# A change to a kernel

A Trainium2 kernel in Tile. Each change is traced through the code before it is run; then its result is given, and at the end why.

## The kernel

This version passes the check below.

~~~python
from contextlib import ExitStack
import concourse.bass as bass
import concourse.tile as tile
from concourse import mybir
from concourse._compat import with_exitstack
F32 = mybir.dt.float32
AF = mybir.ActivationFunctionType
ALU = mybir.AluOpType
PSUM = bass.MemoryType.PSUM
P = 128
HALF = 512
STEPS = 5
EPS = 1e-5
SQ = 32
NSQ = P // SQ
W3A, W3B, W4A, W4B, W5A, W5B, U3, U5, WG = range(9)
B3, B4, B5, BU3, BU5 = range(5)
R11, R21, R22, T1, T2, T3, T4 = range(7)
S1, S2, S4 = range(3)
LIGHT, ANY, BLOCK = range(3)
PLACES = (2, 3, 5, 6, 7)
UNITS = ((0, 0), (1, 1), (0, 1), (1, 0))
@with_exitstack
def tile_two_gnn_layers(
    ctx: ExitStack,
    tc: tile.TileContext,
    x: bass.AP,
    adjT: bass.AP,
    weights: bass.AP,
    biases: bass.AP,
    gbias: bass.AP,
    out: bass.AP,
):
    nc = tc.nc
    pin = tc.keep_in_program_order
    B, N, D = x.shape
    NC = N // P
    NH = N // HALF
    CH = HALF // P
    lo, hi = bass.ts(0, HALF), bass.ts(1, HALF)
    const = ctx.enter_context(tc.tile_pool(name="const", bufs=1))
    pre = ctx.enter_context(tc.tile_pool(name="pre", bufs=4))
    nat = ctx.enter_context(tc.tile_pool(name="nat", bufs=4))
    flip = ctx.enter_context(tc.tile_pool(name="flip", bufs=2))
    sums = ctx.enter_context(tc.tile_pool(name="sums", bufs=3))
    tr = ctx.enter_context(tc.tile_pool(name="tr", bufs=6))
    agg = ctx.enter_context(tc.tile_pool(name="agg", bufs=4))
    work = ctx.enter_context(tc.tile_pool(name="work", bufs=4))
    small = ctx.enter_context(tc.tile_pool(name="small", bufs=2))
    dram = ctx.enter_context(tc.tile_pool(name="dram", bufs=1, space=bass.MemoryType.DRAM))
    ps_m = ctx.enter_context(tc.tile_pool(name="ps_m", bufs=3, space=PSUM))
    ps_g = ctx.enter_context(tc.tile_pool(name="ps_g", bufs=5, space=PSUM))
    def dma(out, in_):
        pin(nc.sync.dma_start(out=out, in_=in_))
    def load_x(b):
        xt = pre.tile([P, NC, D], F32, tag="xt", name=f"xt_{b}")
        dma(xt, x[b].rearrange("(p c) d -> p c d", c=NC))
        return xt
    xts = {b: load_x(b) for b in range(2)}
    adj_op = const.tile([P, 7, CH, HALF], F32, tag="adj", name="adj_op")
    r12 = [agg.tile([P, 2, HALF], F32, tag="mT", name=f"r12_{i}") for i in range(2)]
    for slot, kh in ((R11, 0), (R21, 1)):
        dma(adj_op[:, slot], adjT[:, bass.ts(kh, CH), 0:HALF])
    for i in range(2):
        dma(r12[i], adjT[:, bass.ts(i, 2), HALF:N])
    dma(adj_op[:, R22], adjT[:, bass.ts(1, CH), HALF:N])
    for b in range(2, 4):
        xts[b] = load_x(b)
    gb = const.tile([P, D], F32, tag="gb", name="gb")
    dma(gb, gbias.to_broadcast([P, D]))
    w_sb = const.tile([P, 9, D], F32, tag="w", name="w_sb")
    dma(w_sb, weights)
    b_sb = const.tile([P, 5], F32, tag="b", name="b_sb")
    dma(b_sb, biases)
    mhalf = const.tile([P, NC], F32, tag="mhalf", name="mhalf")
    pin(nc.gpsimd.memset(mhalf, -0.5))
    def adj_sums(slots):
        for c in slots:
            pin(nc.vector.tensor_sub(adj_op[:, T1, c], r12[c // 2][:, c % 2], adj_op[:, R11, c]))
            pin(nc.vector.tensor_sub(adj_op[:, T2, c], adj_op[:, R22, c], adj_op[:, T1, c]))
            pin(nc.vector.tensor_sub(adj_op[:, T3, c], adj_op[:, R22, c], r12[c // 2][:, c % 2]))
            pin(nc.vector.tensor_sub(adj_op[:, T4, c], adj_op[:, R21, c], adj_op[:, T2, c]))
    bsum = const.tile([P, 3], F32, tag="bsum", name="bsum")
    def weight_sums():
        for wa, wb in ((W3A, W3B), (W4A, W4B), (W5A, W5B)):
            pin(nc.vector.tensor_add(w_sb[:, wa, :], w_sb[:, wa, :], w_sb[:, wb, :]))
        pin(nc.vector.tensor_sub(w_sb[:, W3A, :], w_sb[:, W3A, :], w_sb[:, W4A, :]))
        for i, (ba, bb) in enumerate(((B3, BU3), (B4, BU3), (B5, BU5))):
            pin(nc.vector.tensor_add(bsum[:, i : i + 1], b_sb[:, ba : ba + 1], b_sb[:, bb : bb + 1]))
    def normalize(dst, src, nm, then):
        stats, mv, ve, rstd, nmr = {}, {}, {}, {}, {}
        def statistics(i, cs):
            if i not in stats:
                stats[i] = small.tile([P, NC, 6], F32, tag="stats", name=f"stats_{nm}{i}")
            for c in cs:
                pin(nc.vector.bn_stats(stats[i][:, c, :], src[i][:, c, :]))
        def scales(i):
            mv[i] = small.tile([P, NC, 2], F32, tag="mv", name=f"mv_{nm}{i}")
            for c in range(NC):
                pin(nc.vector.bn_aggr(mv[i][:, c, :], stats[i][:, c, :]))
            ve[i] = small.tile([P, NC], F32, tag="ve", name=f"ve_{nm}{i}")
            pin(nc.vector.tensor_scalar_add(ve[i], mv[i][:, :, 1], EPS))
            rstd[i] = small.tile([P, NC], F32, tag="rstd", name=f"rstd_{nm}{i}")
            pin(nc.gpsimd.tensor_tensor(rstd[i], ve[i], mhalf, ALU.pow))
        def shift(i):
            nmr[i] = small.tile([P, NC], F32, tag="nmr", name=f"nmr_{nm}{i}")
            pin(
                nc.vector.scalar_tensor_tensor(
                    nmr[i], mv[i][:, :, 0], -1.0, rstd[i], ALU.mult, ALU.mult
                )
            )
        def relu(i):
            for c in range(NC):
                pin(
                    nc.scalar.activation(
                        dst[i][:, :, c],
                        src[i][:, c, :],
                        AF.Relu,
                        bias=nmr[i][:, c : c + 1],
                        scale=rstd[i][:, c : c + 1],
                    )
                )
        first, second = range(CH), range(CH, NC)
        yield ANY
        statistics(0, range(NC))
        yield ANY
        scales(0)
        statistics(1, first)
        yield ANY
        shift(0)
        statistics(1, second)
        scales(1)
        relu(0)
        then(0)
        yield ANY
        shift(1)
        relu(1)
        then(1)
    def pair_sums(hN, nm):
        s = sums.tile([P, 3, D, CH], F32, tag="s", name=f"s_{nm}")
        (l11, l12), (l21, l22) = [(h[:, :, 0:CH], h[:, :, CH:NC]) for h in hN]
        pin(nc.vector.tensor_add(s[:, S1], l21, l22))
        pin(nc.vector.tensor_sub(s[:, S2], s[:, S1], l11))
        def others():
            pin(nc.vector.tensor_sub(l21, l11, l21))
            pin(nc.vector.tensor_sub(s[:, S4], l12, s[:, S2]))
        return s, others
    def product(bank, left, right, start=True):
        for c in range(CH):
            pin(
                nc.tensor.matmul(
                    bank,
                    left[:, :, c],
                    right[c],
                    start=start and c == 0,
                    stop=c == CH - 1,
                    skip_group_check=True,
                )
            )
    def operand(slot):
        return [adj_op[:, slot, c] for c in range(CH)]
    def quadrants(hN):
        return [(h[:, :, 0:CH], h[:, :, CH:NC]) for h in hN]
    def transposed_pair(nm):
        return [agg.tile([P, N], F32, tag="mT", name=f"mT_{nm}_{i}") for i in range(2)]
    def aggregate(hN, s, nm, place):
        def bank(k):
            return ps_m.tile([P, HALF], F32, tag="pm", name=f"pm{k}_{nm}")
        def kept(k, src):
            t = agg.tile([P, HALF], F32, tag=f"k{k}", name=f"{k}_{nm}", bufs=1)
            pin(nc.scalar.copy(t, src))
            return t
        (l11, l12), (s3, l22) = quadrants(hN)
        mT = transposed_pair(nm)
        a = bank("a")
        product(a, l11, operand(R11))
        p1 = kept("p1", a)
        place(1)
        b = bank("b")
        product(b, l12, operand(R21))
        pin(nc.vector.tensor_add(mT[0][:, lo], b, p1))
        place(2)
        product(a, s[:, S2], operand(T2), start=False)
        u2 = kept("u2", a)
        place(3)
        c = bank("c")
        product(c, s[:, S1], operand(T1))
        p5 = kept("p5", c)
        place(4)
        product(a, s3, operand(T3), start=False)
        pin(nc.vector.tensor_add(mT[1][:, hi], a, p5))
        place(5)
        product(c, s[:, S4], operand(R22), start=False)
        pin(nc.vector.tensor_add(mT[0][:, hi], c, u2))
        place(6)
        product(a, l22, operand(T4), start=False)
        pin(nc.scalar.copy(mT[1][:, lo], a))
        place(7)
        return mT
    def aggregate_plainly(hN, nm, place):
        (l11, l12), (l21, l22) = quadrants(hN)
        mT = transposed_pair(nm)
        r12_op = [r12[c // 2][:, c % 2] for c in range(CH)]
        k = 0
        for cols, upper, lower in ((lo, operand(R11), operand(R21)), (hi, r12_op, operand(R22))):
            banks = [ps_g.tile([P, HALF], F32, tag="pg", name=f"pq_{nm}_{i}_{k}") for i in range(2)]
            for right, lefts in ((upper, (l11, l21)), (lower, (l12, l22))):
                for i in range(2):
                    product(banks[i], lefts[i], right, start=right is upper)
                    if right is lower:
                        pin(nc.scalar.copy(mT[i][:, cols], banks[i]))
                    k += 1
                    place(k)
        return mT
    def scratch_for(kind, nm):
        scratch = dram.tile([P, N], F32, tag=f"{kind}_{nm}", name=f"{kind}_{nm}")
        return scratch, scratch.rearrange("(a y) (k f) -> k y a f", a=NSQ, k=NSQ)
    def by_blocks(hN, k):
        return hN[bass.ts(k, SQ)].rearrange("y (a e) j -> y a (e j)", e=SQ)
    def natural_tile(nm, tag="hN"):
        return nat.tile([P, D, NC], F32, tag=tag, name=f"{tag}_{nm}")
    def natural_from(hT, nm):
        stored = []
        for i in range(2):
            sq = flip.tile([P, NSQ, SQ, NC], F32, tag="sq", name=f"sq_{nm}_{i}")
            for nh in range(NH):
                js = bass.ts(nh, CH)
                pin(
                    nc.vector.transpose(
                        sq[:, :, :, js].rearrange("p k e j -> p j k e"),
                        hT[i][:, bass.ts(nh, HALF)].rearrange("p (j k e) -> p j k e", j=CH, k=NSQ),
                    )
                )
            scratch, blocks = scratch_for("fn", f"{nm}_{i}")
            dma(scratch, sq.rearrange("p k e j -> p (k e j)"))
            stored.append(blocks)
        hN = []
        for i in range(2):
            h = natural_tile(f"{nm}_{i}")
            for k in range(NSQ):
                dma(by_blocks(h, k), stored[i][k])
            hN.append(h)
        return hN
    def transposed_from(scratch, nm):
        sq = flip.tile([P, NSQ, SQ, NC], F32, tag="sq", name=f"sqt_{nm}")
        dma(sq.rearrange("p k e j -> p (k e j)"), scratch)
        hT = tr.tile([P, N], F32, tag="hT", name=f"hT_{nm}")
        def squares():
            for nh in range(NH):
                js = bass.ts(nh, CH)
                pin(
                    nc.vector.transpose(
                        hT[:, bass.ts(nh, HALF)].rearrange("p (j k e) -> p j k e", j=CH, k=NSQ),
                        sq[:, :, :, js].rearrange("p k e j -> p j k e"),
                    )
                )
        return hT, squares
    parked = {}
    x1s = {}
    def prelude(pair, kept=None):
        both = (2 * pair, 2 * pair + 1)
        first = pair == 0
        for b in both:
            if b not in xts:
                xts[b] = load_x(b)
        xt = [xts.pop(b) for b in both]
        yield LIGHT
        h0 = [natural_tile(f"a{b}", "hP") for b in both]
        def add_bias(i):
            for c in range(NC):
                pin(nc.gpsimd.tensor_add(xt[i][:, c, :], xt[i][:, c, :], gb))
        yield from normalize(h0, xt, f"a{pair}", add_bias)
        if not first:
            yield ANY
            s, others = pair_sums(h0, f"a{pair}")
            yield ANY
            others()
        yield BLOCK
        if first:
            aT = aggregate_plainly(h0, f"a{pair}", place)
        else:
            aT = aggregate(h0, s, f"a{pair}", place if kept is not None else lambda k: None)
        for units in (UNITS[:2], UNITS[2:]):
            yield ANY
            for i, g in units:
                pt = ps_g.tile([P, CH, D], F32, tag="pg", name=f"po_{both[i]}_{g}")
                for j in range(CH):
                    pin(
                        nc.tensor.matmul(
                            pt[:, j, :],
                            aT[i][:, bass.ts(g * CH + j, P)],
                            w_sb[:, WG, :],
                            start=True,
                            stop=True,
                        )
                    )
                half = xt[i][:, bass.ts(g, CH), :]
                pin(nc.vector.tensor_add(half, pt, half))
        for i, b in enumerate(both):
            x1s[b] = dram.tile([P, NC, D], F32, tag=f"x1d_{b}", name=f"x1d_{b}")
        hN = [natural_tile(f"b{b}", "hP") for b in both]
        parked[pair] = []
        def park(i):
            scratch, blocks = scratch_for("ft", f"{both[i]}")
            for k in range(NSQ):
                dma(blocks[k], by_blocks(hN[i], k))
            dma(x1s[both[i]], xt[i])
            parked[pair].append((scratch, blocks))
        yield from normalize(hN, xt, f"b{pair}", park)
        if kept is not None:
            kept[pair] = hN
    background = {"gen": None, "kind": None}
    todo = []
    def proceed():
        background["kind"] = next(background["gen"], None)
    def preludes(first):
        for pair in range(first, B // 2):
            yield from prelude(pair)
    fixed = {}
    def place(k):
        if k in fixed:
            for piece in fixed.pop(k):
                piece()
        elif k in (5, 6) and todo:
            todo.pop(0)()
        elif background["kind"] == LIGHT or (background["kind"] == ANY and k in PLACES):
            proceed()
    def put(k, piece):
        fixed.setdefault(k, []).append(piece)
    def gates(mT, hT, nm):
        def view(t, u):
            return t[u[0]][:, bass.ts(u[1], HALF)]
        def add(bank, w, moving, start, stop):
            pin(
                nc.tensor.matmul(
                    bank, w_sb[:, w, :], moving, start=start, stop=stop, skip_group_check=True
                )
            )
        banks, rh, z = {}, {}, {}
        for u in UNITS:
            tag = f"{nm}_{u[0]}{u[1]}"
            pg = ps_g.tile([P, HALF], F32, tag="pg", name=f"pr_{tag}")
            add(pg, W4A, view(mT, u), True, False)
            add(pg, U3, view(hT, u), False, True)
            r = work.tile([P, HALF], F32, tag="r", name=f"r_{tag}")
            pin(nc.scalar.activation(r, pg, AF.Sigmoid, bias=bsum[:, 1:2]))
            pin(nc.vector.tensor_mul(r, r, view(hT, u)))
            banks[u], rh[u] = pg, r
        for u in UNITS:
            add(banks[u], W3A, view(mT, u), False, True)
            t = work.tile([P, HALF], F32, tag="z", name=f"z_{nm}_{u[0]}{u[1]}")
            pin(nc.scalar.activation(t, banks[u], AF.Sigmoid, bias=bsum[:, 0:1]))
            z[u] = t
        for u in UNITS:
            tag = f"{nm}_{u[0]}{u[1]}"
            pg = ps_g.tile([P, HALF], F32, tag="pg", name=f"pv_{tag}")
            add(pg, W5A, view(mT, u), True, False)
            add(pg, U5, rh[u], False, True)
            hv = work.tile([P, HALF], F32, tag="hv", name=f"hv_{tag}", bufs=3)
            pin(nc.scalar.activation(hv, pg, AF.Tanh, bias=bsum[:, 2:3]))
            h = view(hT, u)
            pin(nc.vector.tensor_sub(hv, hv, h))
            pin(nc.vector.tensor_mul(hv, hv, z[u]))
            pin(nc.vector.tensor_add(h, h, hv))
    pairs = B // 2
    kept = {}
    one, two = prelude(0, kept), prelude(1, kept)
    def run(gen, n):
        for _ in range(n):
            next(gen, None)
    def later(gen, n=1):
        return lambda: run(gen, n)
    state = {}
    def sums_of(i):
        st = state[i]
        st["s"], others = pair_sums(st["hN"], st["nm"])
        others()
    def begin(i, pair, hN):
        state[i] = {"pair": pair, "step": 0, "hN": hN, "nm": f"b{pair}"}
    def transposes(i, pair):
        both = [transposed_from(parked[pair][k][0], f"{2 * pair + k}") for k in range(2)]
        state[i]["next hT"] = [hT for hT, _ in both]
        return [squares for _, squares in both]
    def start_first():
        begin(0, 0, kept[0])
        sums_of(0)
        for k, piece in enumerate(transposes(0, 0)):
            put(3 + k, piece)
    def start_second():
        begin(1, 1, kept[1])
        sums_of(1)
    run(one, 6)
    put(1, lambda: adj_sums(range(0, 2)))
    put(2, lambda: adj_sums(range(2, 4)))
    put(4, later(two, 3))
    put(5, later(two, 2))
    put(6, later(two, 1))
    put(8, later(two, 2))
    run(one, 1)
    put(1, later(one, 3))
    put(2, later(one, 1))
    put(3, later(one, 1))
    put(5, later(one, 1))
    put(7, start_first)
    run(two, 1)
    weight_sums()
    def step(i):
        st = state[i]
        pair, n = st["pair"], st["step"]
        nm = f"{pair}_{n}"
        if n == 0:
            hT = st["hT"] = st.pop("next hT")
        last = n == STEPS - 1
        follower = pair + 2
        if last and follower < pairs:
            for k, piece in enumerate(transposes(i, follower)):
                put(2 + k, piece)
            new = [natural_tile(f"{follower}_{k}", "hP") for k in range(2)]
            for k in range(2):
                for q in range(NSQ):
                    dma(by_blocks(new[k], q), parked[follower][k][1][q])
        hT = st["hT"]
        mT = aggregate(st["hN"], st["s"], nm, place)
        gates(mT, hT, nm)
        hN = natural_from(hT, nm)
        st["step"] += 1
        st["hN"], st["nm"] = hN, nm
        if not last:
            put(7, lambda: sums_of(i))
            return
        for k in range(2):
            todo.append(output(2 * pair + k, hN[k]))
        if follower < pairs:
            nxt = st["next hT"]
            begin(i, follower, new)
            state[i]["next hT"] = nxt
            put(7, lambda: sums_of(i))
        else:
            st["pair"] = None
    def output(b, h):
        x1 = pre.tile([P, NC, D], F32, tag="xt", name=f"x1_{b}")
        dma(x1, x1s[b])
        def piece():
            view = x1.rearrange("p j d -> p d j")
            pin(nc.vector.tensor_add(view, view, h))
            dma(out[b].rearrange("(p c) d -> p c d", c=NC), x1)
        return piece
    def between():
        if background["kind"] == BLOCK:
            proceed()
    put(1, later(two, 3))
    put(2, later(two, 1))
    put(5, later(two, 1))
    put(6, later(two, 1))
    put(7, start_second)
    step(0)
    for k, piece in enumerate(transposes(1, 1)):
        put(2 + k, piece)
    background["gen"] = preludes(2)
    proceed()
    step(1)
    while any(st["pair"] is not None for st in state.values()):
        for i in range(2):
            if state[i]["pair"] is not None:
                between()
                step(i)
    for piece in todo:
        piece()
def kernel(**inputs):
    import numpy as np
    import concourse.bacc as bacc
    from concourse.bass_utils import run_bass_kernel_spmd
    def at(name):
        return np.asarray(inputs[name])
    B, N, D = at("x").shape
    nch = N // P
    adj = at("adj").reshape(P, nch, P, nch)
    mats = []
    for name in ("L1_gnn_w3_w", "L1_gnn_w4_w", "L1_gnn_w5_w"):
        w = at(name)
        mats += [w[:, :D].T, w[:, D:].T]
    mats += [at("L1_gnn_u3_w").T, at("L1_gnn_u5_w").T, at("L0_gnn_weight")]
    cols = [at(f"L1_gnn_{n}_b") for n in ("w3", "w4", "w5", "u3", "u5")]
    laid = {
        "x": at("x"),
        "adjT": adj.transpose(2, 3, 1, 0).reshape(P, nch, N),
        "weights": np.stack(mats, axis=1),
        "biases": np.stack(cols, axis=1),
        "gbias": at("L0_gnn_bias").reshape(1, D),
    }
    nc = bacc.Bacc("TRN2", target_bir_lowering=False, num_devices=1)
    arrays, args = {}, []
    for name, a in laid.items():
        a = np.ascontiguousarray(a)
        arrays[f"in_{name}_dram"] = a
        args.append(nc.dram_tensor(f"in_{name}_dram", a.shape, mybir.dt.from_np(a.dtype), kind="ExternalInput").ap())
    args.append(nc.dram_tensor("out_0_dram", (B, N, D), F32, kind="ExternalOutput").ap())
    with tile.TileContext(nc) as tc:
        tile_two_gnn_layers(tc, *args)
    r = run_bass_kernel_spmd(nc, [arrays], core_ids=[0])
    return r.results[0]["out_0_dram"]
~~~

## The check

Each version is built for the chip and then run in the instruction-level simulator with its race detector on. The run must end, and the outputs must be finite and agree with the reference within bounds. A version can fail by a data race, a semaphore race, a deadlock, NaN or inf, wrong values, a read of memory that it has not written, or a refusal by the build. The simulator fills memory that was never written with NaN and refuses most reads of bytes that still belong to an earlier tile. Tile gives a tile its slot at its first write; tiles of one tag take their slots in the order in which the code first writes them, while other ready work may be reordered; a deadlock over slots is found when the kernel is built. The race detector takes semaphore waits and drains, with what follows from them, as order. Queue order serves between TensorE's matmuls and transposes, except in the row-tile case below; on another engine it does not order a compute instruction's write after an earlier compute instruction's read, whatever the distance. It also counts as data races, when nothing orders them, two engines on one PSUM bank and 32-partition quadrant, reads included; two matmuls from different row tiles of one tiling mode into one bank and quadrant; and two Pool instructions in which different Q7 cores both read or both write the same 16 partitions, the cores being counted from each operand's start partition. A wait on an engine's compute instruction covers its earlier compute instructions. Most reads of SBUF or PSUM bytes last written under another tensor's name are refused, padding included.

## Change 1, to the kernel above

~~~diff
--- before.py
+++ after.py
@@ -17,7 +17,7 @@
 B3, B4, B5, BU3, BU5 = range(5)
 R11, R21, R22, T1, T2, T3, T4 = range(7)
 S1, S2, S4 = range(3)
-LIGHT, ANY, BLOCK = range(3)
+LIGHT, ANY, BLOCK, HOLD = range(4)
 PLACES = (2, 3, 5, 6, 7)
 UNITS = ((0, 0), (1, 1), (0, 1), (1, 0))
 @with_exitstack
@@ -313,17 +313,23 @@
     todo = []
     def proceed():
         background["kind"] = next(background["gen"], None)
+    loaded = set()
     def preludes(first):
         for pair in range(first, B // 2):
+            before = pair - 1 - pair % 2
+            while before >= first and before not in loaded:
+                yield HOLD
             yield from prelude(pair)
     fixed = {}
     def place(k):
-        if k in fixed:
-            for piece in fixed.pop(k):
-                piece()
-        elif k in (5, 6) and todo:
+        taken = k in fixed or (k in (5, 6) and todo)
+        if k in (5, 6) and todo:
             todo.pop(0)()
-        elif background["kind"] == LIGHT or (background["kind"] == ANY and k in PLACES):
+        for piece in fixed.pop(k, ()):
+            piece()
+        if taken:
+            return
+        if background["kind"] == LIGHT or (background["kind"] == ANY and k in PLACES):
             proceed()
     def put(k, piece):
         fixed.setdefault(k, []).append(piece)
@@ -414,11 +420,14 @@
         follower = pair + 2
         if last and follower < pairs:
             for k, piece in enumerate(transposes(i, follower)):
-                put(2 + k, piece)
+                put(6 + k, piece)
             new = [natural_tile(f"{follower}_{k}", "hP") for k in range(2)]
             for k in range(2):
                 for q in range(NSQ):
                     dma(by_blocks(new[k], q), parked[follower][k][1][q])
+            loaded.add(follower)
+            if background["kind"] == HOLD:
+                proceed()
         hT = st["hT"]
         mT = aggregate(st["hN"], st["s"], nm, place)
         gates(mT, hT, nm)
~~~

### Trace

1. Hunks in order.
   - Constants: a fourth yield kind, `HOLD`, is added.
   - `preludes`: a set `loaded` is added. Pair p yields `HOLD` until pair `p - 1 - p % 2` is loaded. This moves every access of later preludes, among them those to tags `xt` (4 slots), `hP` (4 slots), `s`, and the PSUM tags.
   - `place`: a `todo` piece and fixed pieces can now both run at k = 5 or 6, `todo` first.
   - `step`, last trip: the `squares` pieces move from places 2, 3 to 6, 7 (tags `sq`, `hT`). After the DMAs into `new` (tag `hP`), `loaded.add(follower)` runs, and `proceed()` if the kind is `HOLD`.

2. Does the new name cover all kinds? `range(4)` gives HOLD = 3. `place` tests only LIGHT and ANY, and `between` only BLOCK, so HOLD leaves only through `step`. Closed by those tests.

3. Moved squares. `transposed_from` still issues its DMA into `sq` at the head of the step, and the piece reads it at place 6 or 7. The next `sq` writers are in `natural_from`, after `gates`. With `bufs=2`, both old tiles have been read by then in code order. For `hT` there are 6 slots: two for each stream and two new ones. The new tiles are written before the current `gates`, with 2 + 2 + 2 = 6 live. The next user of "next hT" is that stream's following step 0. This closes at `tr = ... bufs=6`.

4. `todo` with fixed at place 6: the output piece adds into `x1` and stores it, then `squares` runs on the same engine, touching `hT` and `sq`. No bytes are shared. Fixed[7] can hold `sums_of(other)` followed by `squares`, which also touch different tiles. Closed.

5. Does the generator reach the parked data in time? A prelude (pair ≥ 1) yields LIGHT, A1–A4 (normalize), A5, A6 (sums), BLOCK, A7, A8, N1–N4. After the first `step(0)`, `proceed()` gives LIGHT for pair 2.
   - step(1) n=0: place 1 → A1; 2, 3 are fixed; 5 → A2, 6 → A3.
   - step(0) n=1: places 2, 3, 5, 6 → A4, A5, A6, BLOCK. Then `between` → A7.
   - step(1) n=1: A8, N1, N2, N3.
   - step(0) n=2: 2 → N4, 3 → pair 3 (`before` = 1 < 2, no hold) LIGHT, 4 → A1, 5 → A2, 6 → A3.
   - step(1) n=2: A4, A5, A6, BLOCK. `between` → A7.
   - step(0) n=3: A8, N1, N2, N3.
   - step(1) n=3: 2 → N4, 3 → end of pair 3.
   
   Pairs 2 and 3 are both parked before n = 4, so `parked[follower][k]` exists. Closed.

6. What follows pair 3? If a pair 4 exists, `before = 4 - 1 - 0 = 3` is not loaded, so the kind is HOLD. step(0) n=4 loads follower 2; its `proceed()` returns HOLD again. step(1) n=4 loads follower 3, and `proceed()` enters `prelude(4)`, which loads x for b = 8, 9 and yields LIGHT. B itself is not printed (`setup_inputs` is left out). HOLD has an effect only with at least five pairs, so the deliberate mechanism points to B ≥ 10.

7. `xt` slots on that path: `x1_0`, `x1_1` take the slots of xt 4, 5; xt 8, 9 take those of xt 6, 7, whose last use is `dma(x1s[both[i]], xt[i])` in pair 3's finished `park`. `x1_2`, `x1_3` follow `x1_0`, `x1_1`, whose pieces run at places 5, 6 of step(1) n=4, before `output` is called. Closed.

8. `hP` slots: `nat` has 4 per tag. Order of first writes: h0 of pair 3 (a6, a7), then b6, b7, then new2 (two tiles) into the first pair of slots, then new3 (two tiles) into the second. All four are now held by new2 and new3. new2 is last read in stream 0's step for pair 2, n=0; new3 only in stream 1's following step. The next first writes are h0 of pair 4 (a8, a9). When do they come?

9. Pair 4 during step(1) n=4: place 1 (LIGHT) → A1; 2 → A2 (`statistics`); 3 → A3 (`scales`); place 4 is not in PLACES; 5 and 6 are taken by `todo`; 7 is fixed. Then step(0), pair 2, n=0: nothing is fixed at 2 or 3. Place 2 resumes A3: `shift(0)`, `relu(0)`. Place 3 resumes A4: `shift(1)`, `relu(1)`. So a8 and a9 are first written inside the very aggregate that reads new2.

10. Can `relu(0)` get a slot at place 2? new2_0 gives l11 and l12. Its readers are `pair_sums`/`others` at place 7 of the step before, `product(a, l11, ...)` and `product(b, l12, ...)`. All stand before place(2), so a8 waits only for the second product. Closed.

11. Can `relu(1)` get one at place 3? The only tile that can free up is new2_1: its halves are `s3` (written by `others`) and `l22`. The readers still to come are `product(a, s3, operand(T3), start=False)` after place(4) and `product(a, l22, operand(T4), start=False)` after place(6). new3 is not released before stream 1's later step. So a9's first write waits for the `l22` matmuls.

12. Does anything earlier than `l22` wait for that activation? `relu(1)` is a pinned `nc.scalar.activation`. The next pinned ScalarE instruction is `p5 = kept("p5", c)`, after place(3). The Trainium skill states that the ScalarE queue is strict FIFO, and `pin = tc.keep_in_program_order` fixes the order in which the instructions enter it. So p5's copy stands behind `relu(1)`.
    - `tensor_add(mT[1][:, hi], a, p5)` needs p5; the `l22` product accumulates into `a` and must follow that read.
    - `product(c, s[:, S4], ..., start=False)` writes bank c and must follow p5's copy of c; it also stands before the `l22` product on TensorE.
    
    The cycle is: relu(1) → slot of new2_1 → `l22` product → add of a and p5 → p5 copy → relu(1).

13. Could another slot break the cycle? A fifth `hP` slot does not exist. new3's tiles must survive until stream 1's step, which is later in every queue. In the version before, pair 4 started at step(1) n=3, with `relu` at places 5, 6 of step(0) n=4, where the slots of b6, b7 were free. There new3 was the waiter, and its DMA only needed the `l22` product, which did not depend on it. The hold reverses this order.

14. Weighing: the moved squares, the `todo` order and the `xt` slots close. The slot cycle of step 12 is fixed by pinned order, and Tile finds a deadlock over slots when the kernel is built. It is certain once a fifth pair exists. With only four pairs HOLD never occurs and nothing else found fails; B is the remaining uncertainty. Forecast: a deadlock over the `hP` slots at `relu(1)` of pair 4.

Verdict before the run: it deadlocks (chance of passing: 14 in 100).

### Result

The version deadlocked.

~~~text
DeadlockException: Deadlock detected!
Tile hP_a9_2379 (needed by I-2604, InstActivation from kernel.py::115) is waiting for a slot of tag 'hP' of pool 'nat' (bufs=4); all of that tag's slots are held by hP_2_1_2196, hP_3_0_2355, hP_3_1_2356, hP_a8_2378.
If the tiles on a line above must be live at the same time, raise bufs= for their tag or give some of them another tag.
  line 507, in kernel: with tile.TileContext(nc) as tc:
~~~

## Trying a fix

Steps 11 and 12 found it: `hP_a9_2379` is the `relu(1)` tile of pair 4, I-2604, and awaits the slot of `hP_2_1_2196`. The repair must start pair 4 after `step(1)`, so that `relu(1)` follows the `l22` product; leaving `HOLD` in `between` does this within four slots.

~~~diff
--- before.py
+++ after.py
@@ -427,6 +427,4 @@
                     dma(by_blocks(new[k], q), parked[follower][k][1][q])
             loaded.add(follower)
-            if background["kind"] == HOLD:
-                proceed()
         hT = st["hT"]
         mT = aggregate(st["hN"], st["s"], nm, place)
@@ -456,5 +454,5 @@
         return piece
     def between():
-        if background["kind"] == BLOCK:
+        if background["kind"] in (BLOCK, HOLD):
             proceed()
     put(1, later(two, 3))
~~~

Pair 4 now spends places 1 to 3 of stream 0's next step on A1 to A3; both activations fall at places 2 and 3 of stream 1's step, after the last `l22` read. Pairs 4 and 5 are still parked by n=3. The loads of x now follow `x1_2` and `x1_3`, into slots that the first output stores free. What remains is a fault in the moved squares that the deadlock hid; that weighs little. Chance of passing: 85 in 100.

The patched version passed the check.

The run confirms that the cycle is gone; it ran in the simulator, not on a chip. Neither hunk was tested alone. The patch cures the fault and keeps `HOLD`. It gives up the overlap of pair 4's load and first statistics with stream 1's last trip. "must start pair 4 after `step(1)`" says too much: `relu(1)` can write only once the `l22` product has run, but in the code it need only stand behind the copy `p5` on ScalarE, since nothing that this product needs is queued there after that copy. The earlier pieces need not move.

## Why change 1 failed

The first write of a tile that waits for a slot must not stand, on a strictly ordered queue, ahead of work that the freeing of that slot depends on. The order comes from `pin` and the slot count from `bufs=4`; the Trainium skill's strict FIFO for ScalarE agrees. Before the change, prelude 4 began earlier, so its relus took the slots of `hP` tiles 6 and 7 from pair 3's second normalization, already free.

On a chip. The build stops while the instructions are being ordered, so no program exists and nothing reaches a chip.

The trace in hindsight. Steps 8 to 12 decided it and hold. The recount of yields in steps 5 and 9 agrees, including the relus of pair 4 at places 2 and 3. Step 6 could only infer B ≥ 10, since the body of `setup_inputs` is not printed; a tile of batch 8 or 9 in the message settles that a fifth pair exists. Step 13's account of the earlier order also recounts correctly. The patched version's pass bears out that the moved squares and the `todo` order hid no further fault that the check finds.

To carry over. When a change moves background work that takes slots of a shared tag, list the live tiles at its new first writes. Then check whether the slot it waits for is freed only by work that depends on something queued behind it on the same pinned engine.
